# A change to a kernel

A Trainium2 kernel in Tile for eight cores. Each change is traced through the code before it is run; then its result is given, and at the end why.

## The inputs

From the reference program:

~~~python
kernel_name = 'mk_sandwich_d1_jaxref_r8_494994'
~~~

The reference program's inputs, by name, type and shape, before any split over the cores:

~~~text
L0_attn_x: bfloat16 [4, 1024, 128]
L0_attn_w_down_q: bfloat16 [64, 128]
L0_attn_w_down_kv: bfloat16 [64, 128]
L0_attn_w_up_q: bfloat16 [1024, 64]
L0_attn_w_up_k: bfloat16 [1024, 64]
L0_attn_w_up_v: bfloat16 [1024, 64]
L0_attn_w_out: bfloat16 [128, 1024]
L0_attn_ln_scale: bfloat16 [128]
L0_attn_ln_bias: bfloat16 [128]
L0_ffn_router_kernel_DE: bfloat16 [128, 8]
L0_ffn_kernel_gating_EDF: bfloat16 [8, 128, 256]
L0_ffn_kernel_up_EDF: bfloat16 [8, 128, 256]
L0_ffn_kernel_down_EFD: bfloat16 [8, 256, 128]
~~~

## The kernel

This version passes the check below. Parts that the changes do not touch are left out, as marked.

~~~python
import numpy as np
from concourse import bass, mybir
dt = mybir.dt
F16, BF, F32 = dt.float16, dt.bfloat16, dt.float32
ACT = mybir.ActivationFunctionType
ALU = mybir.AluOpType
PSUM = bass.MemoryType.PSUM
EPS = 1e-5
# ... lines 9 to 15 stand in the diff
    inv = 1.0 / 10000.0 ** (np.arange(0, 64, 2, dtype=np.float32) / 64)
    fr = np.outer(np.arange(1024, dtype=np.float32), inv)
    cos = np.concatenate([np.cos(fr), np.cos(fr)], -1)[:, ::2].T
    sin = np.concatenate([np.sin(fr), np.sin(fr)], -1)[:, ::2].T
    C = np.concatenate([cos, cos, cos, cos], 0)
    S = np.concatenate([-sin, sin, -sin, sin], 0)
    tab = np.stack([C, S], 1)
    rope = np.zeros((2, 128, 2, 1024), np.float32)
    for half in range(2):
        for t in range(4):
            own = half * 512 + 4 * np.arange(128) + t
            par = (1 - half) * 512 + 4 * np.arange(128) + t
            rope[half, :, :, OWN_POS[t] * 128 : OWN_POS[t] * 128 + 128] = tab[:, :, own]
# ... lines 29 to 38 left out
def kernel(tc, ins, outs):
# ... lines 40 to 45 left out
    x_d = ins[pre + "x"]
    import contextlib
    st = contextlib.ExitStack()
    with st:
        cp = st.enter_context(tc.tile_pool(name="const", bufs=1))
        wp = st.enter_context(tc.tile_pool(name="work", bufs=4))
        pS = st.enter_context(tc.tile_pool(name="pS", bufs=2, space=PSUM))
# ... lines 53 to 60 stand in the diff
        every_t = [cp.tile([128, 8, n * 128], BF, name=f"every{t}") for t, n in STORES]
        okm = cp.tile([1, 8], F32, name="okm")
        oks = cp.tile([1, 8, 8], F32, name="oks")
        every = [every_t[0][:], every_t[1][:], every_t[2][:, :, 0:128], every_t[2][:, :, 128:256]]
        main = st.enter_context(contextlib.ExitStack())
        cc = main.enter_context(
# ... lines 67 to 73 stand in the diff
        def mm(o, l, r, start=True, stop=True, **kw):
            return nc.tensor.matmul(o, l, r, start=start, stop=stop, **kw)
        def bank(tag="m", dtype=F32):
            if tag == "m":
                return pM.tile([128, 512 if dtype == F32 else 1024], dtype, name="bm", tag="m")
            return {"Y": Y, "pt": Y[:, 256:512].bitcast(F16), "ptb": Y[:, 256:512].bitcast(BF), "ao": Y[:, 128:256], "py": Y[:, 0:128]}[tag]
        Y = pY.tile([128, 512], F32, name="Y")
        held = set()
        def lock(name):
            while name in held:
                yield "hop"
            held.add(name)
# ... lines 86 to 88 left out
        ph = nc.gpsimd.snap(1 - (ppid & 1))
        pr = nc.s_assert_within(ppid >> 1, 0, 3)
        x_sb = cp.tile([128, 8, 128], BF, name="x_sb")
        cst = cp.tile([128, 384], F16, name="cst")
        rope = cp.tile([128, 2, 1024], F16, name="rope")
        xo = x_d[0, bass.ds(half * 512, 512), :].rearrange("(p t) d -> p t d", t=4)
        xp = x_d[0, bass.ds((1 - half) * 512, 512), :].rearrange("(p t) d -> p t d", t=4)
        nc.sync.dma_start(out=x_sb[:, 0:2, :], in_=xo[:, 0:2, :])
        nc.sync.dma_start(out=x_sb[:, 2:4, :], in_=xp[:, 0:2, :])
        epsh = cp.tile([128, 1], F32, name="epsh")
        nc.vector.memset(epsh[:], float(EPS * EPS / (1.0 + EPS)))
# ... lines 100 to 106 left out
        nc.gpsimd.dma_start(out=sbr[:, 0, :], in_=ins[pre + "ln_scale"][:].unsqueeze(0))
        nc.gpsimd.dma_start(out=sbr[:, 1, :], in_=ins[pre + "ln_bias"][:].unsqueeze(0))
        wqk = cp.tile([128, 4, 128], BF, name="wqk")
        nc.sync.dma_start(out=wqk[:, :, 0:64], in_=ins[pre + "w_up_q"][bass.ds(half * 512, 512), :].rearrange("(t p) c -> p t c", p=128))
        nc.sync.dma_start(out=wqk[:, :, 64:128], in_=ins[pre + "w_up_k"][bass.ds(half * 512, 512), :].rearrange("(t p) c -> p t c", p=128))
        nc.sync.dma_start(out=x_sb[:, 4:6, :], in_=xp[:, 2:4, :])
        nc.sync.dma_start(out=x_sb[:, 6:8, :], in_=xo[:, 2:4, :])
        for a in range(2):
            nc.sync.dma_start(
                out=rope[:, :, 512 * a : 512 * a + 512],
                in_=rope_d[bass.ds(half, 1), :, :, 512 * a : 512 * a + 512].rearrange("o p a b -> p (o a) b"),
# ... lines 118 to 120 left out
        cka = cp.tile([128, 8, 65], F16, name="cka")
        ident = cst[:, 0:128]
        perm = cst[:, 128:384]
        identb = cp.tile([128, 128], BF, name="identb")
        nhalf = cp.tile([128, 4], F32, name="nhalf")
        wv = cp.tile([128, 4, 128], BF, name="wv")
        wT = [cp.tile([128, 4, 256], BF, name=f"wT{s}") for s in range(2)]
        kT = [cp.tile([128, 1024], F16, name=f"kT{j}") for j in range(NJ)]
        qT = [cp.tile([128, 4, 2, 256], F16, name=f"qT{j}") for j in range(NJ)]
# ... lines 130 to 135 stand in the diff
            e.memset(qT[j][64:128, :, 0, :], 0.0)
            e.memset(qT[j][0:64, :, 1, :], 0.0)
        nc.gpsimd.memset(wv[:], 0.0)
        nc.gpsimd.tensor_copy(identb[:], ident)
        wdT = cp.tile([128, 128], F16, name="wdT")
        sbf = cp.tile([128, 2], F32, name="sbf")
        bet = cp.tile([128, 1], F32, name="bet")
# ... lines 143 to 145 left out
        def down_weight():
            ps = wps["d"] = bank("m")
            mm(ps[:, 0:128], wdn[:], ident)
            for k in range(2):
                mm(ps[:, 384 + k : 385 + k], sbr[:, k, :], one[:])
            nc.scalar.copy(wdTu[:], ps[:, 0:128])
            nc.vector.tensor_copy(sbf[:], ps[:, 384:386])
            nc.vector.tensor_scalar(wdT[:], ps[:, 0:128], sbf[:, 0:1], float((1.0 + EPS) ** -0.5), ALU.mult, ALU.mult)
            nc.vector.tensor_copy(sb2[:], ps[:, 384:386])
        def down_bias():
            mm(wps["d"][:, 256:257], wdTu[:], sb2[:, 1:2])
        def up_mm(j2):
            ps = wps[j2] = bank("m")
            for k in range(2):
                mm(ps[:, k * 256 : k * 256 + 256], wqk[:, 2 * j2 + k, :], perm)
        def up_copy(j2, s):
            r = slice(64 * s, 64 * s + 64)
            nc.scalar.copy(wT[s][r, 2 * j2 : 2 * j2 + 2, :].rearrange("p a b -> p (a b)"), wps[j2][r, :])
        bsx = cp.tile([128, 8, 6], F32, name="bsx")
        mvx = cp.tile([128, 8, 2], F32, name="mvx")
        rh = cp.tile([128, 8], F32, name="rh")
        ry = cp.tile([128, 8], F32, name="ry")
        xn = cp.tile([128, 8, 128], F16, name="xn")
        xnT = cp.tile([128, 1024], F16, name="xnT")
        cT = cp.tile([128, 1024], F16, name="cT")
        def g_stats(g):
            for i in range(4 * g, 4 * g + 4):
                nc.vector.bn_stats(bsx[:, i, :], x_sb[:, i, :])
            for i in range(4 * g, 4 * g + 4):
                nc.vector.bn_aggr(mvx[:, i, :], bsx[:, i, :])
            s = slice(4 * g, 4 * g + 4)
            nc.scalar.activation(rh[:, s], mvx[:, s, 1], ACT.Sqrt, bias=epsh[:, 0:1])
            nc.vector.reciprocal(rh[:, s], rh[:, s])
        def g_norm(g):
            for i in range(4 * g, 4 * g + 4):
                nc.vector.tensor_scalar(xn[:, i, :], x_sb[:, i, :], mvx[:, i, 0:1], rh[:, i : i + 1], ALU.subtract, ALU.mult)
        def g_trans(g):
            pt = bank("pt")
            for i in range(4 * g, 4 * g + 4):
                nc.tensor.transpose(pt[:, (i % 4) * 128 : (i % 4) * 128 + 128], xn[:, i, :], ident)
            nc.scalar.copy(xnT[:, 512 * g : 512 * g + 512], pt)
# ... lines 187 to 191 left out
        def g_cka(g):
            pt = bank("pt")
# ... lines 194 to 217 left out
        for si, (q0, C) in enumerate(SEGS):
# ... lines 219 to 222 left out
        Sb, Pb, Ob, Onb = {}, {}, {}, {}
        def QK(i):
            if i >= len(blocks):
                return
            si, q0, C, j, b, nb = blocks[i]
            S = Sb[i] = pS.tile([128, 1024], F32, name="S")
# ... lines 229 to 236 left out
        def PV(i):
            si, q0, C, j, b, nb = blocks[i]
# ... lines 239 to 241 left out
                Ob[0] = pO.tile([128, 512], F32, name="O")
            Ov = Ob[0][:, 0 : 2 * nq * 66].rearrange("p (h t c) -> p h t c", h=2, t=nq)
            for kk in range(nk):
                kt = b * nk + kk
                for h in range(2):
                    for t in range(nq):
                        mm(
# ... lines 249 to 255 left out
            if b == nb - 1:
                if j == 0:
                    Onb[si] = wp.tile([128, nq, 512], F16, name="On", bufs=3)
                On = Onb[si]
                t0 = q0 // 128
                rl = rl_all[:, t0 : t0 + nq, 2 * j : 2 * j + 2].rearrange("p t h -> p h t")
                nc.vector.reciprocal(rl, Ov[:, :, :, 64])
                nc.vector.tensor_tensor(
                    On[:, :, j * 128 : j * 128 + 128].rearrange("p t (h c) -> p h t c", h=2),
                    Ov[:, :, :, 0:64],
                    rl.unsqueeze(3).to_broadcast([128, 2, nq, 64]),
                    ALU.mult,
                )
        wo = cp.tile([128, 512], BF, name="wo")
        M = cp.tile([128, 4, 128], F16, name="M")
        wr = cp.tile([128, 8], BF, name="wr")
        wg = cp.tile([128, 8, 256], BF, name="wg")
        wu = cp.tile([128, 8, 256], BF, name="wu")
        wdw = cp.tile([128, 8, 2, 128], BF, name="wdw")
        def late_loads():
            for t in (wo[0:1, 0:1], wr[0:1, 0:1], wg[0:1, 0, 0:1], wu[0:1, 0, 0:1], wdw[0:1, 0, 0, 0:1]):
                nc.vector.tensor_copy(t, cT[0:1, 1023:1024])
            nc.sync.dma_start(out=wo[:], in_=ins[pre + "w_out"][:, bass.ds(half * 512, 512)])
            wv_d = ins[pre + "w_up_v"][bass.ds(half * 512, 512), :].rearrange("(t h p) c -> h p t c", h=2, p=64)
            nc.sync.dma_start(out=wv[0:64, :, 0:64], in_=wv_d[0])
            nc.sync.dma_start(out=wv[64:128, :, 64:128], in_=wv_d[1])
            nc.sync.dma_start(out=wr[:], in_=ins["L0_ffn_router_kernel_DE"][:, :])
            nc.sync.dma_start(out=wg[:], in_=ins["L0_ffn_kernel_gating_EDF"][:, :, :].rearrange("e d f -> d e f"))
            nc.sync.dma_start(out=wu[:], in_=ins["L0_ffn_kernel_up_EDF"][:, :, :].rearrange("e d f -> d e f"))
            nc.sync.dma_start(out=wdw[:], in_=ins["L0_ffn_kernel_down_EFD"][:, :, :].rearrange("e (a p) d -> p e a d", p=128))
        y_sb = cp.tile([128, 4, 128], F32, name="y_sb")
        H = "hop"
        def build_M():
            woT = cp.tile([128, 4, 128], BF, name="woT")
            yield from lock("Y")
            for k in range(4):
                nc.tensor.transpose(bank("ptb")[:, k * 128 : k * 128 + 128], wo[:, k * 128 : k * 128 + 128], identb[:])
            yield H
            nc.vector.tensor_copy(woT[:].rearrange("p a b -> p (a b)"), bank("ptb"))
            yield H
            held.discard("Y")
            ps = bank("m")
# ... lines 298 to 311 stand in the diff
                nc.gpsimd.tensor_scalar(ry[:, t : t + 1], mvx[:, i, 1:2], EPS, None, ALU.add)
            nc.gpsimd.tensor_tensor(ry[:, 0:4], ry[:, 0:4], nhalf[:, 0:4], ALU.pow)
            for t in range(4):
                i = OWN_POS[t]
                nc.gpsimd.tensor_scalar(y_sb[:, t, :], x_sb[:, i, :], mvx[:, i, 0:1], ry[:, t : t + 1], ALU.subtract, ALU.mult)
        def late_units():
            for j in range(NJ):
                yield from lock("Y")
                unit(j, False, 3, tags=("Y",))
                yield H
                held.discard("Y")
        def out_proj(On, t, mid=None):
            yield from lock("Y")
            pt = bank("pt")
            for j in range(NJ):
                nc.tensor.transpose(pt[:, j * 128 : j * 128 + 128], On[:, t, j * 128 : j * 128 + 128], ident)
            yield H
            OnT = wp.tile([128, 4, 128], F16, name="OnT")
            nc.vector.tensor_copy(OnT[:].rearrange("p a b -> p (a b)"), pt[:])
            if mid:
                mid()
            yield H
            ao_ps = bank("ao")
            for j in range(NJ):
# ... lines 336 to 369 stand in the diff
            t, n = STORES[k]
            ov = out[:, :, :].flatten_outer_dims().rearrange("(r p t) d -> p r t d", r=8, p=128)
            nc.sync.dma_start(out=ov[:, :, t : t + n, :], in_=every_t[k][:].rearrange("p r (t d) -> p r t d", t=n))
        def ln_rstd(src, res):
            bs = wp.tile([128, 6], F32, name="bs")
            mv = wp.tile([128, 2], F32, name="mv", bufs=8)
            r = wp.tile([128, 1], F32, name="r", bufs=8)
            nc.vector.bn_stats(bs[:], src)
            yield 200
            nc.vector.bn_aggr(mv[:], bs[:])
            yield 100
            nc.vector.tensor_scalar(r[:], mv[:, 1:2], EPS, None, ALU.add)
            nc.gpsimd.tensor_tensor(r[:], r[:], nhalf[:, 0:1], ALU.pow)
            res[:] = [mv[:, 0:1], r[:]]
            yield H
# ... lines 385 to 391 stand in the diff
            yield from tail_rest(ao, t, mine, lambda: publish(t))
        def tail_rest(ao, t, dest, done):
            st_ = []
            yield from ln_rstd(ao[:], st_)
            held.discard("Y")
            x1 = wp.tile([128, 128], F32, name="x1")
            nc.vector.tensor_scalar(x1[:], ao[:], st_[0], st_[1], ALU.subtract, ALU.mult)
            yield 256
            nc.vector.tensor_add(x1[:], x1[:], x_sb[:, OWN_POS[t], :])
            yield 200
            yield from ln_rstd(x1[:], st_)
            th = wp.tile([128, 128], F16, name="th")
            nc.vector.tensor_scalar(th[:], x1[:], st_[0], st_[1], ALU.subtract, ALU.mult)
            yield H
            yield from lock("Y")
            pt = bank("pt")
            nc.tensor.transpose(pt[:, 0:128], th[:], ident)
            yield H
            tT = wp.tile([128, 128], F16, name="tT")
            nc.vector.tensor_copy(tT[:], pt[:, 0:128])
            yield H
            mm(bank("ao")[:, 0:8], tT[:], wr[:])
            W = wp.tile([128, 8], F32, name="W")
            def router():
                yield H
                lg = wp.tile([128, 8], F32, name="lg")
                nc.vector.tensor_copy(lg[:], bank("ao")[:, 0:8])
                yield 70
                srt = wp.tile([128, 8], F32, name="srt")
                nc.vector.max(srt[:], lg[:])
                yield 70
                nm = wp.tile([128, 1], F32, name="nm")
                nc.vector.tensor_scalar(nm[:], srt[:, 0:1], -1.0, None, ALU.mult)
                yield H
                held.discard("Y")
                ex = wp.tile([128, 8], F32, name="ex")
                sm = wp.tile([128, 1], F32, name="sm")
                nc.scalar.activation(ex[:], srt[:], ACT.Exp, bias=nm[:, 0:1], accum_out=sm[:, 0:1])
                yield H
                d = wp.tile([128, 1], F32, name="d")
                nc.vector.reciprocal(sm[:], sm[:])
                yield 70
                nc.vector.scalar_tensor_tensor(d[:], ex[:, 1:2], -1.0, sm[:], ALU.add, ALU.mult)
                yield H
                tt = wp.tile([128, 1], F32, name="tt")
                nc.scalar.activation(tt[:], d[:], ACT.Tanh, scale=-0.5)
                yield H
                w2 = wp.tile([128, 2], F32, name="w2")
                W2 = wp.tile([128, 8], F32, name="W2")
                nc.vector.tensor_scalar(w2[:, 0:1], tt[:], -0.25, 0.25, ALU.mult, ALU.add)
                nc.vector.tensor_scalar(w2[:, 1:2], tt[:], 0.5, None, ALU.mult)
                yield 140
                nc.vector.tensor_scalar(W2[:], lg[:], srt[:, 1:2], w2[:, 0:1], ALU.is_ge, ALU.mult)
                nc.vector.tensor_scalar(W[:], lg[:], srt[:, 0:1], w2[:, 1:2], ALU.is_equal, ALU.mult)
                yield 140
                nc.vector.tensor_add(W[:], W[:], W2[:])
                yield H
                state["w"] = True
            state = {}
            bg.append(router())
            yield from lock("experts")
            acc = wp.tile([128, 128], F32, name="acc")
            pgu, tg, hh = {}, {}, {}
            for e in range(9):
                if e < 8:
                    p = pgu[e] = bank("m")
                    for f in range(2):
                        mm(p[:, f * 128 : f * 128 + 128], wg[:, e, f * 128 : f * 128 + 128], tT[:])
                    for f in range(2):
                        mm(p[:, 256 + f * 128 : 384 + f * 128], wu[:, e, f * 128 : f * 128 + 128], tT[:])
                    tg[e] = wp.tile([128, 256], F16, name="tg")
                    nc.scalar.activation(tg[e][:], p[:, 0:256], ACT.Tanh, scale=0.5)
                if e >= 1:
                    p, t_ = pgu.pop(e - 1), tg.pop(e - 1)
                    nc.vector.scalar_tensor_tensor(t_[:], t_[:], 1.0, p[:, 0:256], ALU.add, ALU.mult)
                    yield 330
                    hh[e - 1] = wp.tile([128, 256], F16, name="hh", bufs=9)
                    nc.vector.tensor_mul(hh[e - 1][:], t_[:], p[:, 256:512])
                    yield 330
                yield H
            while not state.get("w"):
                yield H
            pys = []
            acc1 = wp.tile([128, 128], F32, name="acc1")
            for a in range(3):
                if a < 2:
                    pys.append(bank("m"))
                    for n in range(4 * a, 4 * a + 4):
                        for f in range(2):
                            mm(pys[a][:, (n % 4) * 128 : (n % 4) * 128 + 128], hh[n][:, f * 128 : f * 128 + 128], wdw[:, n, f, :], start=(f == 0), stop=(f == 1))
                if a > 0:
                    for n in range(4 * a - 4, 4 * a):
                        py = pys[a - 1][:, (n % 4) * 128 : (n % 4) * 128 + 128]
                        ac = (acc, acc1)[n % 2]
                        if n < 2:
                            nc.vector.tensor_scalar(ac[:], py, W[:, n : n + 1], None, ALU.mult)
                        else:
                            nc.vector.scalar_tensor_tensor(ac[:], py, W[:, n : n + 1], ac[:], ALU.mult, ALU.add)
                        yield 263
                if a < 2:
                    yield H
            nc.vector.tensor_add(acc[:], acc[:], acc1[:])
            yield H
            held.discard("experts")
            yield from ln_rstd(acc[:], st_)
            nc.vector.tensor_scalar(acc[:], acc[:], st_[0], st_[1], ALU.subtract, ALU.mult)
# ... lines 498 to 712 stand in the diff
            nc.vector.reduce_sum(bad[:], oks[:].rearrange("p a b -> p (a b)"), axis=mybir.AxisListType.X)
            nc.vector.tensor_scalar(badi[:], bad[:], 65535.5, None, ALU.is_lt)
        def fallback():
            V = nc.vector
            fin = cp.tile([128, 4, 128], BF, name="fin")
            allf = cp.tile([128, 8, 512], BF, name="allf")
            aos = [cp.tile([128, 128], F32, name=f"ao_f{t}") for t in range(4)]
            for t in range(4):
                nc.gpsimd.tensor_copy(aos[t][:], y_sb[:, t, :])
            with tc.For_i(0, 2, 1) as hh:
                if True:
                    r = bass.ds(hh * 512, 512)
# ... lines 725 to 736 left out
                    for j in range(NJ):
# ... lines 738 to 741 left out
                    for t in range(4):
                        c0 = OWN_POS[t] * 128
                        u, o = c0 // 256, c0 % 256
                        On = wp.tile([128, 512], F16, name="Onf", bufs=2)
                        for j in range(NJ):
                            for h in range(2):
                                S = pS.tile([128, 1024], F32, name="S")
                                for c in range(2):
                                    mm(S[:, c * 512 : c * 512 + 512], qT[j][:, u, h, o : o + 128], kT[j][:, c * 512 : c * 512 + 512])
                                mx = wp.tile([128, 1], F32, name="mx")
                                V.reduce_max(mx[:], S[:], axis=mybir.AxisListType.X)
                                V.tensor_scalar(mx[:], mx[:], -0.125, None, ALU.mult)
                                P = wp.tile([128, 1024], BF, name="P")
                                l = wp.tile([128, 1], F32, name="lf")
                                nc.scalar.activation(P[:], S[:], ACT.Exp, bias=mx[:, 0:1], scale=0.125, accum_out=l[:, 0:1])
                                pt = bank("m", BF)
                                for kt in range(8):
                                    nc.tensor.transpose(pt[:, kt * 128 : kt * 128 + 128], P[:, kt * 128 : kt * 128 + 128], identb[:])
                                PT = wp.tile([128, 1024], BF, name="PTf", bufs=2)
                                V.tensor_copy(PT[:], pt[:])
                                O = pO.tile([128, 512], F32, name="O")
                                for kt in range(8):
                                    mm(O[:, 0:64], PT[:, kt * 128 : kt * 128 + 128], cka[:, kt, 0:64], start=(kt == 0), stop=(kt == 7))
                                V.reciprocal(l[:], l[:])
# ... lines 766 to 768 left out
                        V.tensor_add(aos[t][:], bank("ao"), aos[t][:])
# ... lines 770 to 774 left out
            with tc.collective(replica_groups=[list(range(8))], shared_outs=[allf[:]], sems=1) as c2:
                inc = c2.remote_dma_broadcast_einops(allf[:], fin[:].rearrange("p t d -> p (t d)"), remote_sem=c2.sems[0], repeat="R p f -> S p R f")
                c2.wait_inc(c2.sems[0], inc, acquire=[allf[:]])
            ov = out[:, :, :].flatten_outer_dims().rearrange("(r p t) d -> p r (t d)", r=8, p=128)
            nc.gpsimd.dma_start(out=ov, in_=allf[:])
        bg = []
        def run_bg(budget):
            live = list(bg)
            while live and budget > 0:
                for g in list(live):
                    try:
                        c = next(g)
                    except StopIteration:
                        bg.remove(g)
                        live.remove(g)
                        continue
                    if c == H:
                        live.remove(g)
                    else:
                        budget -= c
# ... lines 795 to 823 left out
        nblk = len(blocks)
# ... lines 825 to 827 left out
        for i, (si, q0, C, j, b, nb) in enumerate(blocks):
            if b == 0 and si in first_unit and i > 0:
                todo.append((i, j, False, first_unit[si]))
            if si == 0 and i > 3:
                todo.append((i, j, True, b))
        for i in range(nblk + 1):
            if i < nblk:
# ... lines 835 to 841 left out
            while todo and (todo[0][0] <= i + LOOK and n < 2 or i > 9 and n < 1 and (i < 19 or i % 2 == 0)):
                _, j, isk, u = todo.pop(0)
                unit(j, isk, u, tags=("m", "m", "Y") if i < 13 else ("m",))
# ... lines 845 to 849 left out
                make_xc()
            if i == 12:
                bg.append(build_M())
            run_bg(1000)
            if not closes or i >= 32:
                PV(i - 1)
# ... lines 856 to 866 stand in the diff
            store(k)
        guard_flag()
        any_bad = nc.values_load(badi[0:1, 0:1])
        main.close()
        with tc.If(any_bad, preferred_fallthrough_block=False):
            fallback()
~~~

## The check

Each version is built for the chip and then run in the instruction-level simulator with its race detector on. The run must end, and the outputs must be finite and agree with the reference within bounds. A version can fail by a data race, a semaphore race, a deadlock, NaN or inf, wrong values, a read of memory that it has not written, or a refusal by the build. The simulator fills memory that was never written with NaN and refuses most reads of bytes that still belong to an earlier tile. Tile gives a tile its slot at its first write; tiles of one tag take their slots in the order in which the code first writes them, while other ready work may be reordered; a deadlock over slots is found when the kernel is built.

## Change 1, to the kernel above

~~~diff
--- before.py
+++ after.py
@@ -9,7 +9,7 @@
 NJ = 4
 OWN_POS = [0, 1, 6, 7]
 PAR_POS = [2, 3, 4, 5]
-SEGS = [(256, 256), (0, 128), (128, 128), (512, 256), (768, 256)]
+SEGS = [(256, 256), (0, 128), (128, 128), (512, 128), (768, 128), (640, 128), (896, 128)]
 def input_shard_spec():
     return {"L0_attn_x": (("core_a", "core_b"), None, None)}
 def _tables():
@@ -53,8 +53,8 @@
         pO = st.enter_context(tc.tile_pool(name="pO", bufs=1, space=PSUM))
         pM = st.enter_context(tc.tile_pool(name="pM", bufs=2, space=PSUM))
         pY = st.enter_context(tc.tile_pool(name="pY", bufs=1, space=PSUM))
-        snd = [cp.tile([128, 2, 128], F16, name=f"snd{k}") for k in range(2)]
-        rcv = [cp.tile([128, 8, 256], F16, name=f"rcv{k}") for k in range(2)]
+        snd = [cp.tile([128, n * 128], F16, name=f"snd{k}") for k, n in enumerate((2, 1, 1))]
+        rcv = [cp.tile([128, 8, n * 128], F16, name=f"rcv{k}") for k, n in enumerate((2, 1, 1))]
         mine = cp.tile([128, 4, 128], BF, name="mine")
         PIECES = [(0, 1), (1, 1), (2, 1), (3, 1)]
         STORES = [(0, 1), (1, 1), (2, 2)]
@@ -67,7 +67,7 @@
             tc.collective(
                 replica_groups=[list(range(8))],
                 shared_outs=[r[:] for r in rcv] + [e[:] for e in every_t] + [oks[:]],
-                sems=7,
+                sems=8,
             )
         )
         main.enter_context(tc.manual_schedule())
@@ -130,6 +130,8 @@
         nc.vector.memset(wT[0][64:128], 0.0)
         nc.vector.memset(wT[1][0:64], 0.0)
         nc.gpsimd.memset(nhalf[:], -0.5)
+        ones = cp.tile([128, 1], F16, name="ones")
+        nc.gpsimd.memset(ones[:], 1.0)
         nc.gpsimd.memset(cka[:, :, 64:65], 1.0)
         for j in range(NJ):
             e = nc.vector if j == 0 else nc.gpsimd
@@ -298,14 +300,13 @@
             for k in range(4):
                 mm(ps[:, k * 128 : k * 128 + 128], wv[:, k, :], woT[:, k, :])
             nc.vector.tensor_copy(M[:].rearrange("p a b -> p (a b)"), ps[:])
-        xc = cp.tile([128, 2, 128], F32, name="xc")
-        vx2 = cp.tile([128, 2], F32, name="vx2")
-        x1m = cp.tile([128, 2, 128], F32, name="x1m")
+        xc = cp.tile([128, 128], F32, name="xc")
+        vx2 = cp.tile([128, 1], F32, name="vx2")
+        x1m = cp.tile([128, 128], F32, name="x1m")
         def make_xc():
-            for t in range(2):
-                i = OWN_POS[2 + t]
-                nc.gpsimd.tensor_scalar(xc[:, t, :], x_sb[:, i, :], mvx[:, i, 0:1], None, ALU.subtract)
-            nc.gpsimd.tensor_scalar(vx2[:], mvx[:, 6:8, 1], 1.0 + EPS, None, ALU.add)
+            i = OWN_POS[3]
+            nc.gpsimd.tensor_scalar(xc[:], x_sb[:, i, :], mvx[:, i, 0:1], None, ALU.subtract)
+            nc.gpsimd.tensor_scalar(vx2[:], mvx[:, i, 1:2], 1.0 + EPS, None, ALU.add)
         def make_y():
             for t in range(4):
                 i = OWN_POS[t]
@@ -336,34 +337,35 @@
                 mm(ao_ps[:, 0:128], OnT[:, j, :], M[:, j, :], start=(j == 0), stop=(j == NJ - 1))
             yield H
         def send_partial(On, k):
+            n = (2, 1, 1)[k]
             yield from lock("Y")
             pt = Y[:].bitcast(F16)
-            for t in range(2):
+            for t in range(n):
                 for j in range(NJ):
                     nc.tensor.transpose(pt[:, (4 * t + j) * 128 : (4 * t + j) * 128 + 128], On[:, t, j * 128 : j * 128 + 128], ident)
             yield H
             OnT = wp.tile([128, 8, 128], F16, name="OnT2", bufs=1)
-            nc.vector.tensor_copy(OnT[:].rearrange("p a b -> p (a b)"), pt)
-            yield H
-            yield H
-            for t in range(2):
+            nc.vector.tensor_copy(OnT[:, 0 : 4 * n, :].rearrange("p a b -> p (a b)"), pt[:, 0 : 512 * n])
+            yield H
+            if n > 1:
+                yield H
+            for t in range(n):
                 for j in range(NJ):
                     mm(Y[:, t * 128 : t * 128 + 128], OnT[:, 4 * t + j, :], M[:, j, :], start=(j == 0), stop=(j == NJ - 1))
             yield H
-            nc.vector.tensor_copy(snd[k][:].rearrange("p t d -> p (t d)"), Y[:, 0:256])
+            nc.vector.tensor_copy(snd[k][:], Y[:, 0 : 128 * n])
             yield H
             held.discard("Y")
-            inc = cc.remote_dma_broadcast_einops(rcv[k][:], snd[k][:].rearrange("p t d -> p (t d)"), remote_sem=cc.sems[k], repeat="R p f -> S p R f")
+            inc = cc.remote_dma_broadcast_einops(rcv[k][:], snd[k][:], remote_sem=cc.sems[k], repeat="R p f -> S p R f")
             cc.wait_inc(cc.sems[k], inc, acquire=[rcv[k][:]])
-        def add_partial(yr, t, n):
-            r = rcv[t // 2][:].rearrange("p (a b) f -> p a b f", b=2)
-            c = (t % 2) * 128
-            rv = r[:, bass.ds(pr, 1), bass.ds(ph, 1), c : c + n * 128]
-            y3 = y_sb[:, t : t + n, :].rearrange("p t d -> p (t d)")
-            nc.gpsimd.tensor_add(yr[:].rearrange("p t d -> p (t d)").unsqueeze(1).unsqueeze(1), y3.unsqueeze(1).unsqueeze(1), rv)
+        def add_partial(yr, t):
+            r = rcv[max(0, t - 1)][:].rearrange("p (a b) f -> p a b f", b=2)
+            c = 128 if t == 1 else 0
+            rv = r[:, bass.ds(pr, 1), bass.ds(ph, 1), c : c + 128]
+            nc.gpsimd.tensor_add(yr.unsqueeze(1).unsqueeze(1), y_sb[:, t, :].unsqueeze(1).unsqueeze(1), rv)
         def publish(k):
             t, n = PIECES[k]
-            sem = cc.sems[2 + k]
+            sem = cc.sems[3 + k]
             inc = cc.remote_dma_broadcast_einops(every[k], mine[:, t : t + n, :].rearrange("p t d -> p (t d)"), remote_sem=sem, repeat="R p f -> S p R f")
             cc.wait_inc(sem, inc, acquire=[every[k]])
         def store(k):
@@ -385,7 +387,7 @@
             yield H
         def tail(On, ti, t):
             yr = wp.tile([128, 1, 128], F32, name="yr")
-            yield from out_proj(On, ti, lambda: add_partial(yr, t, 1))
+            yield from out_proj(On, ti, lambda: add_partial(yr[:, 0, :], t))
             ao = wp.tile([128, 128], F32, name="ao")
             nc.vector.tensor_add(ao[:], bank("ao"), yr[:, 0, :])
             yield 200
@@ -498,215 +500,184 @@
             yield 256
             nc.vector.tensor_add(dest[:, t, :], acc[:], x1[:])
             done()
+        OnTl = cp.tile([128, 4, 128], F16, name="OnTl")
+        yrl = cp.tile([128, 128], F32, name="yrl")
+        def early_last(On):
+            yield from lock("Y")
+            for j in range(NJ - 1):
+                nc.tensor.transpose(bank("pt")[:, j * 128 : j * 128 + 128], On[:, 0, j * 128 : j * 128 + 128], ident)
+            add_partial(yrl[:], 3)
+            yield H
+            nc.vector.tensor_copy(OnTl[:, 0:3, :].rearrange("p a b -> p (a b)"), bank("pt")[:, 0:384])
+            yield H
         def last_tail(On):
             V = nc.vector
-            yr = cp.tile([128, 2, 128], F32, name="yr2")
-            add_partial(yr, 2, 2)
+            while early in bg:
+                run_bg(1000)
             nc.scalar.activation(dummy[:], epsh[:], ACT.Silu)
-            OnT = []
-            for t in range(2):
-                pt = bank("m", F16)
-                for j in range(NJ):
-                    nc.tensor.transpose(pt[:, j * 128 : j * 128 + 128], On[:, t, j * 128 : j * 128 + 128], ident)
-                o = wp.tile([128, 4, 128], F16, name="OnT")
-                V.tensor_copy(o[:].rearrange("p a b -> p (a b)"), pt[:, 0:512])
-                OnT.append(o)
-            run_bg(1000)
-            guard_rows()
-            for t in range(2):
-                for j in range(NJ):
-                    mm(Y[:, t * 128 : t * 128 + 128], OnT[t][:, j, :], M[:, j, :], start=(j == 0), stop=(j == NJ - 1))
-            ao = cp.tile([128, 2, 128], F32, name="ao2")
-            V.tensor_add(ao[:].rearrange("p t d -> p (t d)"), Y[:, 0:256], yr[:].rearrange("p t d -> p (t d)"))
-            guard_count(bank("m"))
-            def ln2(src, name):
-                bs = cp.tile([128, 2, 6], F32, name=name + "b")
-                mv = cp.tile([128, 2, 2], F32, name=name + "m")
-                r = cp.tile([128, 2], F32, name=name + "r")
-                for t in range(2):
-                    V.bn_stats(bs[:, t, :], src[:, t, :])
-                for t in range(2):
-                    V.bn_aggr(mv[:, t, :], bs[:, t, :])
-                V.tensor_scalar(r[:], mv[:, :, 1], EPS, None, ALU.add)
-                nc.gpsimd.tensor_tensor(r[:], r[:], nhalf[:, 0:2], ALU.pow)
-                return mv, r
-            def norm2(dst, src, mr):
-                mv, r = mr
-                for t in range(2):
-                    V.tensor_scalar(dst[:, t, :], src[:, t, :], mv[:, t, 0:1], r[:, t : t + 1], ALU.subtract, ALU.mult)
+            pt3 = pS.tile([128, 1024], F32, name="S")[:].bitcast(F16)
+            nc.tensor.transpose(pt3[:, 0:128], On[:, 0, 384:512], ident)
+            V.tensor_copy(OnTl[:, 3, :], pt3[:, 0:128])
+            aop = bank("ao")
+            for j in range(NJ):
+                mm(aop, OnTl[:, j, :], M[:, j, :], start=(j == 0), stop=(j == NJ - 1))
+            ao = cp.tile([128, 128], F32, name="ao2")
+            V.tensor_add(ao[:], aop, yrl[:])
+            held.discard("Y")
             warm = pS.tile([128, 1024], F32, name="S")
             for k in range(18):
                 mm(warm[:, (k % 2) * 512 : (k % 2) * 512 + 512], ident, xnT[:, 0:512])
-            x1 = cp.tile([128, 2, 128], F32, name="x12")
-            cj = cp.tile([128, 2, 128], F32, name="cj")
-            cov = cp.tile([128, 2], F32, name="cov")
-            mv1, r1 = ln2(ao, "l1")
+            bs = cp.tile([128, 6], F32, name="l1b")
+            mv = cp.tile([128, 2], F32, name="l1m")
+            r1 = cp.tile([128, 1], F32, name="l1r")
+            V.bn_stats(bs[:], ao[:])
+            V.bn_aggr(mv[:], bs[:])
+            V.tensor_scalar(r1[:], mv[:, 1:2], EPS, None, ALU.add)
+            nc.gpsimd.tensor_tensor(r1[:], r1[:], nhalf[:, 0:1], ALU.pow)
+            x1 = cp.tile([128, 128], F32, name="x12")
+            cj = cp.tile([128, 128], F32, name="cj")
+            cov = cp.tile([128, 1], F32, name="cov")
+            V.tensor_tensor_reduce(cj[:], ao[:], xc[:], 2.0 / 128.0, 0.0, ALU.mult, ALU.add, cov[:])
             run_bg(1000)
-            for t in range(2):
-                V.tensor_tensor_reduce(cj[:, t, :], ao[:, t, :], xc[:, t, :], 2.0 / 128.0, 0.0, ALU.mult, ALU.add, cov[:, t : t + 1])
-            v2 = cp.tile([128, 2], F32, name="v2")
-            r2 = cp.tile([128, 2], F32, name="r2")
+            v2 = cp.tile([128, 1], F32, name="v2")
+            r2 = cp.tile([128, 1], F32, name="r2")
             V.scalar_tensor_tensor(v2[:], r1[:], -EPS, cov[:], ALU.mult, ALU.add)
-            for t in range(2):
-                V.scalar_tensor_tensor(v2[:, t : t + 1], v2[:, t : t + 1], r1[:, t : t + 1], vx2[:, t : t + 1], ALU.mult, ALU.add)
-            nc.gpsimd.tensor_tensor(r2[:], v2[:], nhalf[:, 0:2], ALU.pow)
-            norm2(x1, ao, (mv1, r1))
+            V.scalar_tensor_tensor(v2[:], v2[:], r1[:], vx2[:], ALU.mult, ALU.add)
+            nc.gpsimd.tensor_tensor(r2[:], v2[:], nhalf[:, 0:1], ALU.pow)
+            V.tensor_scalar(x1[:], ao[:], mv[:, 0:1], r1[:], ALU.subtract, ALU.mult)
             V.tensor_add(x1[:], x1[:], xc[:])
-            th = cp.tile([128, 2, 128], F16, name="th2")
-            for t in range(2):
-                V.tensor_scalar(th[:, t, :], x1[:, t, :], r2[:, t : t + 1], None, ALU.mult)
+            th = cp.tile([128, 128], F16, name="th2")
+            V.tensor_scalar(th[:], x1[:], r2[:], None, ALU.mult)
+            guard_rows()
             run_bg(1000)
             pt = bank("pt")
-            for t in range(2):
-                nc.tensor.transpose(pt[:, t * 128 : t * 128 + 128], th[:, t, :], ident)
-            tT = cp.tile([128, 256], F16, name="tT2")
-            V.tensor_copy(tT[:], pt[:, 0:256])
+            nc.tensor.transpose(pt[:, 0:128], th[:], ident)
+            tT = cp.tile([128, 128], F16, name="tT2")
+            V.tensor_copy(tT[:], pt[:, 0:128])
             while bg:
                 run_bg(1000)
-            pl = Y[:, 0:16]
-            for t in range(2):
-                mm(pl[:, 8 * t : 8 * t + 8], tT[:, t * 128 : t * 128 + 128], wr[:])
-            sg, pu = {}, {}
+            pl = Y[:, 0:8]
+            mm(pl, tT[:], wr[:])
+            sg, pu, hh = {}, {}, {}
             def gates(k):
                 pg = pS.tile([128, 1024], F32, name="S")
                 for e in (2 * k, 2 * k + 1):
                     for f in range(2):
-                        c = (e % 2) * 512 + f * 256
-                        mm(pg[:, c : c + 256], wg[:, e, f * 128 : f * 128 + 128], tT[:])
-                sg[k] = wp.tile([128, 1024], F16, name="sg")
-                for h in range(2):
-                    nc.scalar.activation(sg[k][:, 512 * h : 512 * h + 512], pg[:, 512 * h : 512 * h + 512], ACT.Silu)
-            def ups(e):
-                p = pu[e] = bank("m")
-                for f in range(2):
-                    mm(p[:, f * 256 : f * 256 + 256], wu[:, e, f * 128 : f * 128 + 128], tT[:])
-            lg = cp.tile([128, 2, 8], F32, name="lg2")
-            srt = cp.tile([128, 2, 8], F32, name="srt2")
-            ex = cp.tile([128, 2, 8], F32, name="ex2")
-            dn = cp.tile([128, 2, 8], F32, name="dn2")
-            sm = cp.tile([128, 2], F32, name="sm2")
-            d = cp.tile([128, 2], F32, name="d2")
-            tt = cp.tile([128, 2], F32, name="tt2")
-            w2 = cp.tile([128, 2, 2], F32, name="w22")
-            W = cp.tile([128, 2, 8], F32, name="W2")
-            W2 = cp.tile([128, 2, 8], F32, name="W22")
-            hh, py = {}, {}
-            def mul(e):
-                hh[e] = wp.tile([128, 512], F16, name="hh2", bufs=8)
-                V.tensor_mul(hh[e][:], sg[e // 2][:, (e % 2) * 512 : (e % 2) * 512 + 512], pu[e][:])
-            def down(e):
-                if e % 2 == 0:
-                    py["b"] = pO.tile([128, 512], F32, name="O") if e % 4 == 0 else Y
-                p = py[e] = py["b"][:, (e % 2) * 256 : (e % 2) * 256 + 256]
-                for t in range(2):
+                        c = (e % 2) * 256 + f * 128
+                        mm(pg[:, c : c + 128], wg[:, e, f * 128 : f * 128 + 128], tT[:])
+                sg[k] = wp.tile([128, 512], F16, name="sg")
+                nc.scalar.activation(sg[k][:], pg[:, 0:512], ACT.Silu)
+            def ups(k, move=False):
+                p = bank("m")
+                for e in (2 * k, 2 * k + 1):
                     for f in range(2):
-                        mm(p[:, t * 128 : t * 128 + 128], hh[e][:, f * 256 + t * 128 : f * 256 + t * 128 + 128], wdw[:, e, f, :], start=(f == 0), stop=(f == 1))
-            acc = cp.tile([128, 2, 128], F32, name="acc2")
-            accp = cp.tile([128, 2, 128], F32, name="accp")
-            bs3 = cp.tile([128, 2, 6], F32, name="bs3")
-            mv3 = cp.tile([128, 2, 2], F32, name="mv3")
-            r3 = cp.tile([128, 2], F32, name="r3")
-            def add(e, t):
-                p = py[e][:, t * 128 : t * 128 + 128]
+                        c = (e % 2) * 256 + f * 128
+                        mm(p[:, c : c + 128], wu[:, e, f * 128 : f * 128 + 128], tT[:])
+                pu[k] = p
+                if move:
+                    pu[k] = wp.tile([128, 512], F16, name="pus")
+                    nc.scalar.copy(pu[k][:], p[:])
+            lg = cp.tile([128, 8], F32, name="lg2")
+            srt = cp.tile([128, 8], F32, name="srt2")
+            ex = cp.tile([128, 8], F32, name="ex2")
+            dn = cp.tile([128, 8], F32, name="dn2")
+            sm = cp.tile([128, 1], F32, name="sm2")
+            d = cp.tile([128, 1], F32, name="d2")
+            tt = cp.tile([128, 1], F32, name="tt2")
+            w2 = cp.tile([128, 1], F32, name="w22")
+            W = cp.tile([128, 8], F32, name="W2")
+            W2 = cp.tile([128, 8], F32, name="W22")
+            py = {}
+            def mul(k):
+                hh[k] = wp.tile([128, 512], F16, name="hh2")
+                V.tensor_mul(hh[k][:], sg[k][:], pu[k][:])
+            def down(k):
+                if k % 2 == 0:
+                    py["b"] = pO.tile([128, 512], F32, name="O") if k == 0 else Y
+                for e in (2 * k, 2 * k + 1):
+                    p = py[e] = py["b"][:, (e % 4) * 128 : (e % 4) * 128 + 128]
+                    for f in range(2):
+                        c = (e % 2) * 256 + f * 128
+                        mm(p, hh[k][:, c : c + 128], wdw[:, e, f, :], start=(f == 0), stop=(f == 1))
+            acc = cp.tile([128, 128], F32, name="acc2")
+            accp = cp.tile([128, 128], F32, name="accp")
+            bs3 = cp.tile([128, 6], F32, name="bs3")
+            mv3 = cp.tile([128, 2], F32, name="mv3")
+            r3 = cp.tile([128, 1], F32, name="r3")
+            def add(e):
                 if e == 0:
-                    V.tensor_scalar(acc[:, t, :], p, W[:, t, 0:1], None, ALU.mult)
+                    V.tensor_scalar(acc[:], py[e], W[:, 0:1], None, ALU.mult)
                 else:
-                    V.scalar_tensor_tensor(acc[:, t, :], p, W[:, t, e : e + 1], acc[:, t, :], ALU.mult, ALU.add)
+                    V.scalar_tensor_tensor(acc[:], py[e], W[:, e : e + 1], acc[:], ALU.mult, ALU.add)
             def aw(e):
-                w = accp if e == 1 else wp.tile([128, 2, 128], F32, name="aw")
-                for t in range(2):
-                    nc.scalar.mul(w[:, t, :], py[e][:, t * 128 : t * 128 + 128], W[:, t, e : e + 1])
+                w = accp if e == 1 else wp.tile([128, 128], F32, name="aw")
+                nc.scalar.mul(w[:], py[e], W[:, e : e + 1])
                 if e != 1:
-                    for t in range(2):
-                        nc.gpsimd.tensor_add(accp[:, t, :], accp[:, t, :], w[:, t, :])
-            for t in range(2):
-                nc.gpsimd.tensor_scalar(x1m[:, t, :], x1[:, t, :], mvx[:, OWN_POS[2 + t], 0:1], None, ALU.add)
+                    nc.gpsimd.tensor_add(accp[:], accp[:], w[:])
+            nc.gpsimd.tensor_scalar(x1m[:], x1[:], mvx[:, OWN_POS[3], 0:1], None, ALU.add)
             gates(0)
-            V.tensor_copy(lg[:].rearrange("p t e -> p (t e)"), pl)
-            for t in range(2):
-                V.max(srt[:, t, :], lg[:, t, :])
-            V.tensor_tensor(ex[:], srt[:], srt[:, :, 0:1].to_broadcast([128, 2, 8]), ALU.subtract)
+            ups(0)
+            V.tensor_copy(lg[:], pl)
+            V.max(srt[:], lg[:])
+            V.tensor_tensor(ex[:], srt[:], srt[:, 0:1].to_broadcast([128, 8]), ALU.subtract)
             nc.scalar.activation(ex[:], ex[:], ACT.Tanh, scale=0.5)
-            ups(0)
-            ups(1)
+            guard_count(pO.tile([128, 512], F32, name="O"))
             gates(1)
             mul(0)
             V.tensor_scalar(dn[:], ex[:], -1.0, 1.0, ALU.mult, ALU.add)
+            ups(1)
+            V.reciprocal(dn[:], dn[:])
+            guard_send()
+            gates(2)
+            V.scalar_tensor_tensor(ex[:], ex[:], 1.0, dn[:], ALU.add, ALU.mult)
             ups(2)
+            V.reduce_sum(sm[:], ex[:], axis=mybir.AxisListType.X)
+            V.reciprocal(sm[:], sm[:])
+            V.scalar_tensor_tensor(d[:], ex[:, 1:2], -1.0, sm[:], ALU.add, ALU.mult)
+            nc.scalar.activation(tt[:], d[:], ACT.Tanh, scale=-0.5)
+            down(0)
             mul(1)
-            V.reciprocal(dn[:], dn[:])
+            gates(3)
+            V.tensor_tensor(W2[:], lg[:], srt[:, 1:2].to_broadcast([128, 8]), ALU.is_ge)
+            V.tensor_tensor(W[:], lg[:], srt[:, 0:1].to_broadcast([128, 8]), ALU.is_equal)
+            V.tensor_scalar(w2[:], tt[:], -0.5, 0.5, ALU.mult, ALU.add)
             ups(3)
-            gates(2)
+            down(1)
+            V.tensor_scalar(W[:], W[:], tt[:, 0:1], None, ALU.mult)
+            V.scalar_tensor_tensor(W[:], W2[:], w2[:, 0:1], W[:], ALU.mult, ALU.add)
             mul(2)
-            V.scalar_tensor_tensor(ex[:], ex[:], 1.0, dn[:], ALU.add, ALU.mult)
-            ups(4)
+            aw(1)
+            aw(3)
+            down(2)
             mul(3)
-            V.reduce_sum(sm[:], ex[:], axis=mybir.AxisListType.X)
-            ups(5)
-            V.reciprocal(sm[:], sm[:])
-            down(0)
-            V.scalar_tensor_tensor(d[:], ex[:, :, 1], -1.0, sm[:], ALU.add, ALU.mult)
-            nc.scalar.activation(tt[:], d[:], ACT.Tanh, scale=-0.5)
-            gates(3)
-            V.tensor_tensor(W2[:], lg[:], srt[:, :, 1:2].to_broadcast([128, 2, 8]), ALU.is_ge)
-            V.tensor_tensor(W[:], lg[:], srt[:, :, 0:1].to_broadcast([128, 2, 8]), ALU.is_equal)
-            mul(4)
-            down(1)
-            ups(6)
-            V.tensor_scalar(w2[:, :, 0], tt[:], -0.5, 0.5, ALU.mult, ALU.add)
-            V.tensor_tensor(W[:], W[:], tt[:].unsqueeze(2).to_broadcast([128, 2, 8]), ALU.mult)
-            V.tensor_tensor(W2[:], W2[:], w2[:, :, 0:1].to_broadcast([128, 2, 8]), ALU.mult)
-            mul(5)
-            V.tensor_add(W[:], W[:], W2[:])
-            down(2)
             down(3)
-            ups(7)
-            aw(1)
-            add(0, 0)
-            mul(6)
-            add(0, 1)
-            down(4)
-            mul(7)
-            down(5)
-            guard_send()
-            aw(3)
-            add(2, 0)
-            add(2, 1)
-            down(6)
+            add(0)
+            add(2)
             aw(5)
-            down(7)
             for e in (4, 6, 7):
-                for t in range(2):
-                    add(e, t)
-            for t in range(2):
-                V.tensor_add(acc[:, t, :], acc[:, t, :], accp[:, t, :])
-            for t in range(2):
-                V.bn_stats(bs3[:, t, :], acc[:, t, :])
-            for t in range(2):
-                V.bn_aggr(mv3[:, t, :], bs3[:, t, :])
-            for t in range(2):
-                V.tensor_scalar(r3[:, t : t + 1], mv3[:, t, 1:2], EPS, None, ALU.add)
-                nc.gpsimd.tensor_tensor(r3[:, t : t + 1], r3[:, t : t + 1], nhalf[:, 0:1], ALU.pow)
-            for t in range(2):
-                V.tensor_scalar(acc[:, t, :], acc[:, t, :], mv3[:, t, 0:1], r3[:, t : t + 1], ALU.subtract, ALU.mult)
-                V.tensor_add(mine[:, 2 + t, :], acc[:, t, :], x1m[:, t, :])
-                publish(2 + t)
+                add(e)
+            V.tensor_add(acc[:], acc[:], accp[:])
+            V.bn_stats(bs3[:], acc[:])
+            V.bn_aggr(mv3[:], bs3[:])
+            V.tensor_scalar(r3[:], mv3[:, 1:2], EPS, None, ALU.add)
+            nc.gpsimd.tensor_tensor(r3[:], r3[:], nhalf[:, 0:1], ALU.pow)
+            V.tensor_scalar(acc[:], acc[:], mv3[:, 0:1], r3[:], ALU.subtract, ALU.mult)
+            V.tensor_add(mine[:, 3, :], acc[:], x1m[:])
+            publish(3)
         RANGE = (1e-30, 1e30)
         okt = cp.tile([128, 64], F32, name="okt")
         okf = cp.tile([128, 64], F16, name="okf")
-        ones = cp.tile([128, 1], F16, name="ones")
         bad = cp.tile([1, 1], F32, name="bad")
         badi = cp.tile([1, 1], dt.int32, name="badi")
         def guard_rows():
             rl = rl_all[:].rearrange("p a b -> p (a b)")
-            nc.gpsimd.memset(ones[:], 1.0)
-            nc.gpsimd.tensor_scalar(okt[:], rl, RANGE[0], RANGE[1], ALU.max, ALU.min)
+            nc.vector.tensor_scalar(okt[:], rl, RANGE[0], RANGE[1], ALU.max, ALU.min)
             nc.vector.tensor_tensor(okf[:], okt[:], rl, ALU.is_equal)
         def guard_count(ps):
             mm(ps[0:1, 0:64], ones[:], okf[:])
             nc.vector.reduce_sum(okm[:], ps[0:1, 0:64].rearrange("p (a b) -> p a b", a=8), axis=mybir.AxisListType.X)
         def guard_send():
-            sem = cc.sems[6]
+            sem = cc.sems[7]
             inc = cc.remote_dma_broadcast_einops(oks[:], okm[:], remote_sem=sem, repeat="R p f -> S p R f")
             cc.wait_inc(sem, inc, acquire=[oks[:]])
         def guard_flag():
@@ -856,11 +827,14 @@
             si, q0, C, j, b, nb = blocks[i - 1]
             if j == NJ - 1 and closes:
                 On = Onb[si]
-                if si in (0, 3):
-                    bg.insert(0, send_partial(On, si // 3))
-                elif si in (1, 2):
-                    bg.append(tail(On, 0, si - 1))
-        last_tail(Onb[4])
+                if si in (0, 3, 5):
+                    bg.insert(0, send_partial(On, si // 2))
+                elif si in (1, 2, 4):
+                    bg.append(tail(On, 0, si // 2 if si > 2 else si - 1))
+            if i == nblk - 2:
+                early = early_last(Onb[6])
+                bg.insert(0, early)
+        last_tail(Onb[6])
         while bg:
             run_bg(1000)
         for k in range(3):
~~~

### Trace

1. The diff, in order.
 - `SEGS`: five segments become seven.
 - `snd`/`rcv`: three of each, n = 2, 1, 1. `sems` goes from 7 to 8.
 - `ones` is written earlier, on gpsimd.
 - `xc`, `vx2`, `x1m` shrink to one row tile, `OWN_POS[3]` = 7.
 - `send_partial`: n row tiles in Y, one hop fewer for n = 1. `add_partial` takes one t. Publish semaphores start at 3.
 - `early_last` (Y, `OnTl`, `yrl`) is new. `last_tail` handles one row tile and uses tags S, m, O and Y. The guards move, and `guard_send` uses sem 7.
 - The main loop dispatches si 0, 3, 5 to sends, si 1, 2, 4 to tails, and inserts `early` at `nblk - 2`.

2. Are row tiles mapped rightly? Column starts over 128 are: si 0 → 2,3; 1 → 0; 2 → 1; 3 → 4; 4 → 6; 5 → 5; 6 → 7. `PAR_POS` is 2,3,4,5, so sends cover partner t = 0,1 / 2 / 3. `si // 2` gives k = 0, 1, 2. Tails get t = 0, 1, 2, since `si // 2 if si > 2` gives 2 for si 4. `rcv[max(0, t - 1)]` gives 0, 0, 1, 2, with c = 128 only for t = 1, within `rcv[0]`'s 256 columns. Sent and received tiles agree.

3. Semaphores. Sends use 0, 1, 2; publishes 3+k = 3..6; the guard uses 7. That is eight, matching `sems=8`, and no index is shared.

4. Block counts. The S tile has 1024 columns with two heads, so C=256 suggests 4 blocks per j and C=128 suggests 2. Old total: 16+8+8+16+16 = 64. New: 16+6·8 = 64. Boundaries: si 3 is 32–39, si 4 is 40–47, si 5 is 48–55, si 6 is 56–63.

5. Is qT for columns 768 ready by block 40? The `todo` list writes unit 3, formerly needed at block 48 and now at 40. `first_unit` is left out. Unit 2 serves both si 3 and si 5, and si 3 still begins at block 32. The todo indices are computed from `blocks`, so the closer spacing of j follows by itself.

6. On slots, `bufs=3`. On[3] is first written near i = 34; On[0] is read by `send_partial(0)`, inserted at 16. On[4] is first written near 42, and On[1]'s tail transposes near 25. On[5] is near 50, and On[2]'s near 37. On[6] is near 58, and On[3]'s near 42. Each earlier reader is emitted before the new first write, so no slot cycle.

7. Does `early_last` read `rcv[2]` before its wait is emitted? `add_partial(yrl[:], 3)` has no wait of its own; `cc.wait_inc(cc.sems[k]...)` comes at the end of `send_partial(On, 2)`, and both contend for Y. `early` goes in at index 0 at i = 62, ahead of the send if that has no lock yet. By hand: tail 1 takes Y at about 37 and drops it at 41; send 1 holds 42–46; tail 1's router part holds 46–51; tail 2 takes Y at 51 and drops it at about 55–57. Send 2 is inserted at 56 at the front, locks at 57 or 58, copies, multiplies, and discards by about 62. Expert steps of 330 cost a run now and then, but several runs remain before the first try of `early` in run 63. Once the send holds Y, `early` can only follow its discard, and the send and wait are emitted in that same step, before the next yield. The read then follows its wait.

8. `early` reads On columns 0:384 after PV(61), which ends j = 2 (blocks 60 and 61). PV(63) writes 384:512 only. `OnTl[:, 3, :]` comes from the last transpose through an S tile. All four slices are written before the four `mm(aop, ...)`.

9. Unlocked use of Y in `last_tail`: `pt = bank("pt")` follows `held.discard("Y")` and two `run_bg`. Could tail 2 hold Y there? Tail 2's second lock (transpose and logits) is taken when send 2 discards, since tail 2 comes later in the same run and is already waiting at `yield from lock("Y")`; its router frees Y at `held.discard("Y")`, and only then can `early` lock. By then every other tail is past Y: what remains is experts and norms, on m banks and SBUF. `while early in bg` ends, because the holders keep being run. `pl` comes after `while bg`.

10. PSUM slots at the end. Tag m has two: ups(0), ups(1); ups(2) needs `mul(0)`, emitted before it; ups(3) needs `mul(1)`, emitted before it. S has two: pg(2) waits for Silu 0 and pg(3) for Silu 1, both issued earlier. O has one: `guard_count`'s reduce precedes `down(0)`. `down(1)` reuses that bank, `down(2)` takes Y after `lg` has copied `pl`. `sg` and `hh2` have four slots for four tiles.

11. Accumulation: in `down`, each f pair finishes before the next pair's start, so a start that clears a bank's written bits (the Trainium skill on PSUM) hits no open group. `aw(5)` on ScalarE and `add(4)` on VectorE read Y's bank together; Tile orders accesses of two engines within one PSUM tensor.

12. Values. e = 2k, 2k+1 take columns (e%2)·256 + f·128 in gate, up and hh alike. `down` uses the same c against `wdw[:, e, f, :]`. e = 0,2,4,6,7 go to `acc`; 1,3,5 to `accp`; all eight are covered. W = eq·tt + ge·(0.5−0.5tt), as before. `vx2`, `xc` and `cov` use position 7 throughout, and `xc` has zero mean, so the variance formula keeps its terms.

13. Writers and engines. `ones` is set before `guard_count`. `okt` moves to VectorE in SBUF. `rl_all` is complete after PV(63). GpSimd touches only SBUF: `yrl`, `y_sb`, `rcv`, `accp`, `x1m`. `publish(2)` comes from tail 2 during the drain and `publish(3)` at the end, both before `store(2)`.

14. Weighing: no printed line shows a fault. The riskiest new access is the read of `rcv[2]` in `early_last`, closed by the lock order that puts `cc.wait_inc` before Y is free again. The unseen `first_unit` is the remaining doubt, and would show as an unwritten read. The forecast is a pass.

Verdict before the run: it passes the check (chance of passing: 71 in 100).

### Result

The version read memory that it had not written, or went out of bounds.

~~~text
concourse.bass_interp.WorkerFailure: Worker process crashed during simulation: 1 (exit code 1), 5 (exit code 1)
Worker 1 raised RuntimeError: Attempt to read data for sbuf tensor rcv2_117 (id: 11) accessed memory that's uninitialized
(The other workers' errors are in this exception's `raised`, and on stderr.)
~~~

## Trying a fix

The read found `rcv2` unwritten; workers 1 and 5 crashed, and only worker 1's error is printed. Its first reader is `add_partial(yrl[:], 3)`, as `max(0, 3 - 1)` is 2. Only later reads wait on `cc.wait_inc`, which ends `send_partial(On, 2)`. `bg.insert(0, early)` puts `early` ahead of that send, and `lock` keeps no queue. Likely, since lines are left out, tail 2 holds Y longer than step 7 counts; `early` then takes Y first, and the send cannot run until `last_tail` drops it. The repair must hold each reader, before it locks Y, until its send has announced the count. Tails 0 to 2 rest on the same luck, so they get the same test. `last_tail` also writes `bank("pt")` without asking who holds Y; it must wait.

~~~diff
--- before.py
+++ after.py
@@ -80,4 +80,5 @@
         Y = pY.tile([128, 512], F32, name="Y")
         held = set()
+        sent = set()
         def lock(name):
             while name in held:
@@ -359,4 +360,5 @@
             inc = cc.remote_dma_broadcast_einops(rcv[k][:], snd[k][:], remote_sem=cc.sems[k], repeat="R p f -> S p R f")
             cc.wait_inc(cc.sems[k], inc, acquire=[rcv[k][:]])
+            sent.add(k)
         def add_partial(yr, t):
             r = rcv[max(0, t - 1)][:].rearrange("p (a b) f -> p a b f", b=2)
@@ -388,4 +390,6 @@
         def tail(On, ti, t):
             yr = wp.tile([128, 1, 128], F32, name="yr")
+            while max(0, t - 1) not in sent:
+                yield H
             yield from out_proj(On, ti, lambda: add_partial(yr[:, 0, :], t))
             ao = wp.tile([128, 128], F32, name="ao")
@@ -504,4 +508,6 @@
         yrl = cp.tile([128, 128], F32, name="yrl")
         def early_last(On):
+            while 2 not in sent:
+                yield H
             yield from lock("Y")
             for j in range(NJ - 1):
@@ -551,4 +557,6 @@
             guard_rows()
             run_bg(1000)
+            while "Y" in held:
+                run_bg(1000)
             pt = bank("pt")
             nc.tensor.transpose(pt[:, 0:128], th[:], ident)
~~~

Every read of a `rcv` tile now follows its `cc.wait_inc` in program order. The waits come before the Y lock, so the send can still take Y, and `while early in bg` keeps running it. The new loop in `last_tail` ends because any holder of Y advances. Emission may shift past block 63, so tail 2 can overlap the last tail more; a slot deadlock or a second fault in the untested tail remains possible. Chance of passing: 77 in 100.

The patched version passed the check.

The run confirms that the patched version passes; it was not run on a chip. The patch is a cure: `early_last` reads `rcv2` only after its wait is declared. The try's account of who held Y guesses at left-out lines. Neither the tests in the tails nor the `while "Y" in held` loop is proven needed.

## Why change 1 failed

`add_partial(yrl[:], 3)`, the only reader of `rcv2`, was emitted before the `cc.wait_inc` that ends `send_partial(On, 2)`. What decides it is that this `wait_inc` executes nothing and does not guard this core's accesses emitted before it. Before the change the last reader stood in `last_tail`, after the main loop, and the last send entered `bg` at i = 48, so the margin was wide although no printed line enforced it. On a chip nothing would hold the Pool add back either: it would take whatever bytes lie in `rcv2` at that moment (not run).

The trace in hindsight. Step 7 asked the right question and closed it wrongly. It said "several runs remain before the first try of `early` in run 63", but its run numbers were estimates. The lock serves whichever generator is polled first once the name is free.

Step 7 assumed that send 2 gets Y before tail 2's second lock. If tail 2 reaches that lock before send 2 is first polled in run 57, it holds Y through the transpose, the copy, the logits and the router, and the margin shrinks. Costed steps of several generators share the budget of 1000 and can add runs; the printed code does not settle how many.

Step 9 rests on the same order when it says that tail 2 takes Y "when send 2 discards". Step 14 names the lock order as what closes the read and puts the remaining doubt on `first_unit`, which is the wrong place. The patched version replaces the estimate with the test `while 2 not in sent`.

To carry over. When a new generator reads a buffer whose `wait_inc` is emitted by another generator, look for a line that forces that emission first. A polled lock and an estimate of hops do not, least of all when the reader is inserted at the front of the list.
